# A change to a kernel

A Trainium2 kernel in raw Bass for eight cores. Each change is traced through the code before it is run; then its result is given, and at the end why.

## The inputs

From the reference program:

~~~python
kernel_name = 'mk_seq_preln_d1_jaxref_1024_ed2715'
def setup_inputs(seed: int = 0):
    np.random.seed(seed)
    _w = jnp.asarray
    def _L0_attn_setup():
        import jax, jax.numpy as jnp
        import numpy as np
        B, S, E, H = (2, 2048, 1024, 16)
        D = E // H
        key = jax.random.key(seed)
        ks = jax.random.split(key, 8)
        hidden_states = jax.random.normal(ks[0], (B, S, E), dtype=jnp.float32)
        Wq = jax.random.normal(ks[1], (E, E), dtype=jnp.float32) * 0.02
        Wk = jax.random.normal(ks[2], (E, E), dtype=jnp.float32) * 0.02
        Wv = jax.random.normal(ks[3], (E, E), dtype=jnp.float32) * 0.02
        bq = jnp.zeros((E,), jnp.float32)
        bk = jnp.zeros((E,), jnp.float32)
        bv = jnp.zeros((E,), jnp.float32)
        eye = jnp.eye(E, dtype=jnp.float32)
        Wfq = eye + jax.random.normal(ks[4], (E, E), dtype=jnp.float32) * 0.02
        Wfk = eye + jax.random.normal(ks[5], (E, E), dtype=jnp.float32) * 0.02
        bfq = jnp.zeros((E,), jnp.float32)
        bfk = jnp.zeros((E,), jnp.float32)
        return dict(hidden_states=hidden_states, Wq=Wq, bq=bq, Wk=Wk, bk=bk, Wv=Wv, bv=bv, Wfq=Wfq, bfq=bfq, Wfk=Wfk, bfk=bfk)
    _L0_attn_in = _L0_attn_setup()
    def _L0_ffn_setup():
        import jax, jax.numpy as jnp
        import numpy as np
        HIDDEN = 1024
        INNER = 4096
        def _weight_quant(w):
            scale = 1.0 / jnp.clip(jnp.mean(jnp.abs(w)), 1e-05)
            wq = jnp.clip(jnp.round(w * scale), -1.0, 1.0) / scale
            return w + jax.lax.stop_gradient(wq - w)
        def _act_quant(x):
            scale = 127.0 / jnp.clip(jnp.max(jnp.abs(x), axis=-1, keepdims=True), 1e-05)
            xq = jnp.clip(jnp.round(x * scale), -128.0, 127.0) / scale
            return x + jax.lax.stop_gradient(xq - x)
        def _bitlinear(x, w):
            return jnp.einsum('bsi,oi->bso', _act_quant(x), _weight_quant(w))
        key = jax.random.key(seed)
        k0, k1, k2, k3 = jax.random.split(key, 4)
        x = jax.random.normal(k0, (4, 2048, HIDDEN), dtype=jnp.float32)
        w_gate = jax.random.normal(k1, (INNER, HIDDEN), dtype=jnp.float32) / np.sqrt(HIDDEN)
        w_up = jax.random.normal(k2, (INNER, HIDDEN), dtype=jnp.float32) / np.sqrt(HIDDEN)
        w_down = jax.random.normal(k3, (HIDDEN, INNER), dtype=jnp.float32) / np.sqrt(INNER)
        return {'x': x, 'w_gate': w_gate, 'w_up': w_up, 'w_down': w_down}
    _L0_ffn_in = _L0_ffn_setup()
    _d = {
        "L0_attn_hidden_states": _L0_attn_in["hidden_states"],
        "L0_attn_Wq": _L0_attn_in["Wq"],
        "L0_attn_bq": _L0_attn_in["bq"],
        "L0_attn_Wk": _L0_attn_in["Wk"],
        "L0_attn_bk": _L0_attn_in["bk"],
        "L0_attn_Wv": _L0_attn_in["Wv"],
        "L0_attn_bv": _L0_attn_in["bv"],
        "L0_attn_Wfq": _L0_attn_in["Wfq"],
        "L0_attn_bfq": _L0_attn_in["bfq"],
        "L0_attn_Wfk": _L0_attn_in["Wfk"],
        "L0_attn_bfk": _L0_attn_in["bfk"],
        "L0_ffn_w_gate": _L0_ffn_in["w_gate"],
        "L0_ffn_w_up": _L0_ffn_in["w_up"],
        "L0_ffn_w_down": _L0_ffn_in["w_down"],
    }
    _x0 = _d["L0_attn_hidden_states"]
    _d["L0_attn_hidden_states"] = jax.random.normal(jax.random.fold_in(jax.random.key(seed), 1), (4, 4096, 1024), dtype=_x0.dtype)
    del _x0
    return _d
~~~

## The kernel

This version passes the check below. Parts that the changes do not touch are left out, as marked.

~~~python
import numpy as np
import ml_dtypes
import concourse.bass as bass
import concourse.mybir as mybir
from concourse.bass_utils import run_bass_kernel_spmd
from contextlib import ExitStack
F32 = mybir.dt.float32
F16 = mybir.dt.float16
BF16 = mybir.dt.bfloat16
I32 = mybir.dt.int32
F8 = mybir.dt.float8e4
AX = mybir.AxisListType.X
ALU = mybir.AluOpType
ACTF = mybir.ActivationFunctionType
bfd = ml_dtypes.bfloat16
D = 1024
CH = D // 128
DI = 4096
NPAIR = 8
PSTR = 130
EPS = 1e-5
TQ = 16
TKV = 32
NQ = TQ * 128
ROUND32 = 12582912.0
ROUND16 = 1536.0
DEFER = 5
NE = 8
NWST = 4
NWF = 3
NP1 = 10
LAG = 3
NXF = 6
class Token:
    def __init__(self, name):
        self.name = name
        self.sem = None
        self.val = None
class Program:
    COUNT = {"tensor": "cPE", "vector": "cDV", "scalar": "cAC",
             "gpsimd": "cGP"}
    def __init__(self):
        self.lists = {"tensor": [], "vector": [], "scalar": [], "sync": [],
                      "gpsimd": []}
        self.tokens = {}
        self.count = {}
    def at(self, *name):
        if name not in self.tokens:
            self.tokens[name] = Token(name)
        return self.tokens[name]
    def put(self, eng, fn, after=(), done=None, sem=None):
        by = 16 if sem else 1
        sem = sem or (self.COUNT[eng] if done else None)
        if sem:
            self.count[sem] = self.count.get(sem, 0) + by
        if done:
            tok = self.at(*done)
            assert tok.val is None, done
            tok.sem, tok.val = sem, self.count[sem]
        self.lists[eng].append((fn, tuple(a for a in after if a), sem, by))
    def run(self, eng, e, sems):
        seen = {}
        for fn, after, sem, by in self.lists[eng]:
            need = {}
            for tok in after:
                assert tok.val is not None, tok.name
                if tok.val > seen.get(tok.sem, 0):
                    need[tok.sem] = max(need.get(tok.sem, 0), tok.val)
            seen.update(need)
            need = list(need.items())
            for s, v in need[:-1]:
                e.wait_ge(sems[s], v)
            inst = fn(e)
            if need:
                inst.wait_op(sems[need[-1][0]], need[-1][1], "sem-ge")
            if sem:
                inst.then_inc(sems[sem], by)
def build_nc():
    nc = bass.Bass("TRN2", target_bir_lowering=False,
                   dynamic_dma_scratch_size=1024)
    P = Program()
    at = P.at
    def ext(name, shape, dt=F32):
        return nc.dram_tensor(name, shape, dt, kind="ExternalInput")
    x_own, x_oth = ext("x_own", [NQ, D]), ext("x_oth", [NQ, D])
    w_in = {n: ext(n, [D, D]) for n in ("wk", "wfkT", "wvT", "wq", "wfqT")}
    bk8, bq8 = ext("bk8", [128, CH]), ext("bq8", [128, CH])
    b_in = {n: ext(n, [D]) for n in ("bfk", "bfq", "bv")}
    wg_in, wu_in = ext("wgT", [D, DI]), ext("wuT", [D, DI])
    wd_in = ext("wdT", [DI, D])
    id_b, id_h = ext("id_b", [128, 128], BF16), ext("id_h", [128, 128], F16)
    y_out = nc.dram_tensor("y", [NQ, D], F32, kind="ExternalOutput")
    s_eq = nc.dram_tensor("s_eq", [TQ * D, 128], BF16, kind="Internal")
    s_hq = nc.dram_tensor("s_hq", [2 * DI, 128], BF16, kind="Internal")
    top = [1152]
    def region(size):
        top[0] += size
        assert top[0] <= 229344, top[0]
        return top[0] - size
    def sb(name, n, dt, off):
        return nc.alloc_sbuf_tensor_at(name, [128, n], dt, offset=off)
    rSM = region(4096)
    rWG, rWU, rWC = region(32768), region(32768), region(32768)
    rWV, rXR, rLG = region(16384), region(16384), region(8192)
    rXT, rXH, rVS = region(16384), region(6144), region(4160)
    rBB, rKV, rTM = region(8192), region(2112), region(4096)
    rBV, rEL, rWS = region(4096), region(2048), region(8192 * NWST)
    rHQ = region(4096)
    identb = sb("identb", 128, BF16, rSM)
    identh = sb("identh", 128, F16, rSM + 256)
    ones = sb("ones", 128, F32, rSM + 512)
    b8 = sb("b8", 2 * CH, F32, rSM + 1024)
    cst = sb("cst", 8, F32, rSM + 1088)
    absc = sb("absc", 48, F32, rSM + 1152)
    msum = sb("msum", 16, F32, rSM + 1344)
    bnst = sb("bnst", 4 * 12, F32, rSM + 1408)
    mv = sb("mv", 4 * 2, F32, rSM + 1600)
    rr = sb("rr", 4, F32, rSM + 1632)
    nm = sb("nm", 8, F32, rSM + 1664)
    zk = sb("zk", 2, F32, rSM + 1696)
    rz = sb("rz", 2, F32, rSM + 1728)
    ks = sb("ks", 8, F32, rSM + 1760)
    rden = sb("rden", 16, F32, rSM + 1792)
    bn2 = sb("bn2", 12, F32, rSM + 1856)
    mv2 = sb("mv2", 2, F32, rSM + 1920)
    l2 = sb("l2", 16, F32, rSM + 1952)
    hmx = sb("hmx", 8, F32, rSM + 2016)
    hsc = sb("hsc", 32, F32, rSM + 2176)
    nw = sb("nw", 2, F32, rSM + 2112)
    lnv = sb("lnv", 4, F32, rSM + 2144)
    wnat = sb("wnat", CH * D, BF16, rWG)
    wfT = sb("wfT", CH * D, BF16, rWG + 16384)
    wg8 = sb("wg8", CH * DI, F8, rWG)
    stage = sb("stage", 8 * D, F32, rWU)
    wu8 = sb("wu8", CH * DI, F8, rWU)
    wcq = sb("wcq", CH * D, BF16, rWC)
    wck = sb("wck", CH * D, BF16, rWC + 16384)
    wd8 = sb("wd8", 32 * D, F8, rWC)
    wv = sb("wv", CH * D, BF16, rWV)
    vra = sb("vra", 4 * D, F32, rWC)
    vrb = sb("vrb", 4 * D, F32, rWS)
    hmid = sb("hmid", DI, F32, rWV)
    xr = sb("xr", 4 * D, F32, rXR)
    lg = sb("lg", 2 * D, F32, rLG)
    hqs = sb("hqs", DI, BF16, rLG)
    xTs = [sb(f"xT{k}", D, BF16, o) for k, o in enumerate(
        [rXT, rXT + 2048, rXT + 4096, rXT + 6144, rXT + 8192, rXT + 10240,
         rHQ, rHQ + 2048])]
    eqs = [sb(f"eq{k}", D, BF16, o) for k, o in enumerate(
        [rHQ, rXT + 10240, rXT + 12288, rXT + 14336, rHQ + 2048])]
    NEQ = len(eqs)
    brep = sb("brep", 2 * CH * 128, BF16, rXT + 12288)
    silu = sb("silu", 2 * 512, F32, rXT + 8192)
    hqTa = sb("hqTa", DI, BF16, rXT)
    hqTb = sb("hqTb", DI, BF16, rBB)
    hqTc = sb("hqTc", 2 * D, BF16, rXT + 12288)
    hqTd = sb("hqTd", 2 * D, BF16, rHQ)
    xh = sb("xh", D, BF16, rXH)
    ek = sb("ek", 2 * D, BF16, rXH + 2048)
    aqT = sb("aqT", 2 * D, BF16, rXH)
    aq16 = sb("aq16", D, F16, rXH + 4096)
    vst = sb("vst", 2 * NPAIR * PSTR, BF16, rVS)
    eld = [sb("eld0", D, BF16, rEL), sb("eld1", D, BF16, rVS)]
    bkc = sb("bkc", D, F32, rBB)
    bqc = sb("bqc", D, F32, rBB + 4096)
    kvs = sb("kvs", NPAIR * PSTR, BF16, rKV)
    bvb = sb("bvb", D, F32, rBV)
    tmp = sb("tmp", D, F32, rTM)
    wst = sb("wst", NWST * 2048, F32, rWS)
    xr2 = sb("xr2", 2 * D, F32, rWS + 8192 * (NWST - 1))
    def hqT_at(t, c):
        if t % 3 < 2:
            b = (hqTa, hqTb)[t % 3]
        else:
            b, c = (hqTc, hqTd)[c // 16], c % 16
        return b, c * 128
    def xf(t, a=0, b=D):
        s = t % NXF
        r = xr if s < 4 else xr2
        s = s % 4
        return r[:, s * D + a:s * D + b]
    def xT_of(i):
        return xTs[i if i < NE else (i - NE) % 5]
    def vraw(i):
        return (vra if i < 4 else vrb)[:, (i % 4) * D:(i % 4 + 1) * D]
    sems = {}
    st = ExitStack()
    ps = st.enter_context(nc.psum_tensor("ps", [128, 4096], F32))
    AB = [ps[:, 0:1024], ps[:, 1024:2048]]
    G = [ps[:, 0:512], ps[:, 512:1024]]
    U = [ps[:, 1024:1536], ps[:, 1536:2048]]
    T = ps[:, 2048:2560]
    Tb, Th = T.bitcast(BF16), T.bitcast(F16)
    KB = [ps[:, 2560:3072], ps[:, 3072:3584], ps[:, 3584:4096]]
    def pe(fn, after=(), done=None):
        P.put("tensor", fn, after, done)
    def dv(fn, after=(), done=None):
        P.put("vector", fn, after, done)
    def ac(fn, after=(), done=None):
        P.put("scalar", fn, after, done)
    def gp(fn, after=(), done=None):
        P.put("gpsimd", fn, after, done)
    def sp(sem, out, in_, after=(), done=None):
        P.put("sync", lambda e: e.dma_start(out, in_), after, done, sem)
    def spt(sem, out, in_, after=(), done=None):
        P.put("sync", lambda e: e.dma_start(out, in_, transpose=True), after,
              done, sem)
    def acd(sem, out, in_, after=(), done=None):
        P.put("scalar", lambda e: e.dma_start(out, in_), after, done, sem)
    chunks = []
    wnat3 = wnat[...].rearrange("p (j d) -> p j d", d=D)
    def rows(name, j, dst):
        return (name, j, w_in[name].ap()[j * 128:(j + 1) * 128, :],
                lambda s: s, dst[:, j * D:(j + 1) * D])
    def block(b, h):
        return ("wk", 2 * b + h,
                w_in["wk"].ap()[h * 512:(h + 1) * 512,
                                b * 256:(b + 1) * 256]
                .rearrange("(j p) c -> p j c", p=128),
                lambda s: s.rearrange("p (j c) -> p j c", c=256),
                wnat3[:, 4 * h:4 * h + 4, b * 256:(b + 1) * 256])
    chunks += [rows("wvT", j, wv) for j in range(CH)]
    chunks += [rows("wfkT", j, wfT) for j in range(CH)]
    chunks += [block(b, h) for b in range(4) for h in range(2)]
    for j in range(CH):
        chunks += [rows("wq", j, wnat), rows("wfqT", j, wfT)]
    NV = 24
    chunk_id = {(c[0], c[1]): n for n, c in enumerate(chunks)}
    def cast_of(name, j):
        return at("cast", chunk_id[name, j])
    def slot_of(n):
        return stage[:, (n % 8) * D:(n % 8 + 1) * D]
    def load_chunk(n):
        name, j, src, view, _ = chunks[n]
        sp(f"dS{n % 8}", view(slot_of(n)), src,
           [at("cast", n - 8) if n >= 8 else None], ("chunk", n))
    def on_dve(n):
        return n >= 8 and (n % 2 == 0 if n < NV else n % 4 != 3)
    def cast_chunk(n, engs="va"):
        name, j, _, view, o_ = chunks[n]
        if ("v" if on_dve(n) else "a") not in engs:
            return
        i_ = view(slot_of(n))
        after = [at("chunk", n)]
        if n >= NV:
            after.append(at("BK"))
        if on_dve(n):
            dv(lambda e: e.tensor_copy(o_, i_), after, ("cast", n))
        else:
            ac(lambda e: e.activation(o_, i_, ACTF.Copy, bias=0.0, scale=1.0),
               after, ("cast", n))
    WI = [wg_in, wu_in, wd_in]
    def unit_src(w, u):
        if w < 2:
            c, h = u // 2, u % 2
            return WI[w].ap()[c * 128:(c + 1) * 128, h * 2048:(h + 1) * 2048]
        return wd_in.ap()[u * 256:(u + 1) * 256, :].rearrange(
            "(c p) i -> p c i", p=128)
    def unit_dst(w, u):
        return (wg8, wu8, wd8)[w][:, u * 2048:(u + 1) * 2048]
    units = [(1, w, u) for w in range(2) for u in range(16)]
    own = [(2, w, u) for w in range(2) for u in range(16)]
    for u in range(NP1):
        own[4 * u + 3:4 * u + 3] = [(1, 2, u)]
    units += own
    NA = len(units)
    units += [(1, 2, u) for u in range(NP1, 16)] + [(2, 2, u) for u in range(16)]
    unit_id = {k: n for n, k in enumerate(units)}
    cq_slot = {5 + m: m for m in range(9)}
    slot_len = [4 + (4 if i >= NE else 0) +
                (4 if i in cq_slot or TQ <= i < TKV - DEFER else 0)
                for i in range(TKV - 2)]
    slot_units = {i: [] for i in range(TKV)}
    for n in range(NA):
        want = sum(slot_len[:3]) + (n + 1) * sum(slot_len[3:]) / NA
        slot_units[next(i for i in range(TKV - 2) if sum(
            slot_len[:i + 1]) >= want - 1e-6)].append(n)
    unit_slot = {n: i for i, l in slot_units.items() for n in l}
    NB = len([n for n in range(NA) if unit_slot[n] < NE])
    wslot_of = [2 + n % 2 if n < NB else (n - NB) % NWST if n < NA else
                (n - NA) % NWF for n in range(len(units))]
    before = {}
    for n, s in enumerate(wslot_of):
        earlier = [m for m in range(n) if wslot_of[m] == s]
        before[n] = (at("unit", earlier[-1]) if earlier else
                     at("VE", 2 * s + 5) if s < 2 else None)
    last_x = max(m for m in range(len(units)) if wslot_of[m] == NWST - 1)
    def wslot(n):
        s = wslot_of[n]
        return wst[:, s * 2048:(s + 1) * 2048]
    def unit_load(n, put=None):
        ps_, w, u = units[n]
        dst = wslot(n)
        if w == 2:
            dst = dst.rearrange("p (c i) -> p c i", i=D)
        (put or sp)(f"dW{wslot_of[n]}", dst, unit_src(w, u), [before[n]],
                    ("wld", n))
    def unit_gp(n):
        ps_, w, u = units[n]
        if ps_ == 2:
            b = wslot(n)
            gp(lambda e: e.tensor_scalar(
                b, b, msum[:, 4 + w:5 + w], ROUND32, op0=ALU.mult,
                op1=ALU.add), [at("wld", n), at("scale", w)], ("usc", n))
    def unit_ac(n):
        ps_, w, u = units[n]
        b = wslot(n)
        if ps_ == 1:
            k = 16 * w + u
            ac(lambda e: e.activation(
                b, b, ACTF.Abs, bias=0.0, scale=1.0,
                accum_out=absc[:, k:k + 1]), [at("wld", n)], ("unit", n))
        else:
            o = unit_dst(w, u)
            after = [at("usc", n)]
            if w == 0 and u == 0:
                after += [at("CQ", 8)]
            if w == 1 and u == 0:
                after += [at("cast", len(chunks) - 1),
                          at("cast", len(chunks) - 2)]
            if w == 2 and u == 0:
                after += [at("Q", TQ - 1)]
            ac(lambda e: e.activation(
                o, b, ACTF.Sign, bias=cst[:, 1:2], scale=1.0,
                saturate=False), after, ("unit", n))
    def mean_dv1(w):
        dv(lambda e: e.reduce_sum(msum[:, w:w + 1],
                                  absc[:, 16 * w:16 * w + 16], axis=AX),
           [at("unit", unit_id[1, w, 15])], ("msum", w))
    def mean_pe(w, tfree):
        pe(lambda e: e.matmul(T[:, 0:1], ones[...], msum[:, w:w + 1],
                              start=True, stop=True),
           [at("msum", w), tfree], ("MN", w))
    def mean_dv2(w):
        dv(lambda e: e.tensor_scalar(
            msum[:, 12 + w:13 + w], T[:, 0:1], 1.0 / (D * DI), EPS,
            op0=ALU.mult, op1=ALU.max), [at("MN", w)], ("mean", w))
        dv(lambda e: e.reciprocal(msum[:, 4 + w:5 + w],
                                  msum[:, 12 + w:13 + w]),
           [at("mean", w)], ("scale", w))
        f = 1.0 / 127.0 if w < 2 else 1.0
        dv(lambda e: e.tensor_scalar(
            msum[:, 8 + w:9 + w], msum[:, 12 + w:13 + w], f, None,
            op0=ALU.mult), [at("mean", w)], ("deq", w))
    ffn_units = {}
    n1 = NA
    for t, at_oc in enumerate([(1, 2, 3, 4, 5, 6), (3, 4, 6, 7),
                               (2, 3, 4, 5, 6, 7), (2, 3, 4, 5, 6, 7)]):
        ffn_units[t] = {oc: n1 + k for k, oc in enumerate(at_oc)}
        n1 += len(at_oc)
    assert n1 == len(units)
    mean_at = {unit_slot[unit_id[1, w, 15]] + 1: w for w in range(2)}
    def xsrc(i):
        t, src = (i, x_oth) if i < TQ else (i - TQ, x_own)
        return src.ap()[t * 128:(t + 1) * 128, :]
    slot_q = {i: i - TQ for i in range(TQ, TKV - DEFER)}
    late_q = list(range(TQ - DEFER, TQ))
    item_no = [0]
    bank_free = [at("VR", 0), at("VR", 1)]
    item_bank = {}
    def item(key, lhs, rhs, after, done, freed, bank=None):
        b = item_no[0] % 2 if bank is None else bank
        item_no[0] += 1
        item_bank[key] = b
        for h in range(2):
            for c in range(CH):
                l_, r_ = lhs(c), rhs(c, h)
                pe(lambda e, h=h, c=c, l_=l_, r_=r_: e.matmul(
                    AB[b][:, 512 * h:512 * h + 512], l_, r_,
                    start=(c == 0), stop=(c == CH - 1)),
                   (list(after) + [bank_free[b]])
                   if h == 0 and c == 0 else (),
                   done if h == 1 and c == CH - 1 else None)
        bank_free[b] = freed
    def w_rhs(w):
        return lambda c, h: w[:, c * D + 512 * h:c * D + 512 * h + 512]
    def x_lhs(i):
        x = xT_of(i)
        return lambda c: x[:, c * 128:c * 128 + 128]
    def bank4(i):
        return ps[:, 1024 * i:1024 * i + 512].bitcast(BF16)
    def pe_xt4(i):
        for c in range(CH):
            pe(lambda e, c=c: e.transpose(
                bank4(i)[:, c * 128:(c + 1) * 128],
                xh[:, c * 128:(c + 1) * 128], identb[...]),
               [at("XH", i), at("ids")] if c == 0 else (),
               ("XT", i) if c == CH - 1 else None)
    def pe_v4(i, j):
        for h in range(2):
            pe(lambda e, h=h: e.matmul(
                ps[:, 1024 * i + 512 * h:1024 * i + 512 * h + 512],
                xT_of(i)[:, j * 128:j * 128 + 128],
                wv[:, j * D + 512 * h:j * D + 512 * h + 512],
                start=(j == 0), stop=(j == CH - 1)),
               [at("XTe", i), cast_of("wvT", j)] if h == 0 else (),
               ("V", i) if h == 1 and j == CH - 1 else None)
    x_in = [9.9, 12.9, 16.3, 21.1]
    w_in_at = [9.8, 11.4, 14.6, 16.2, 19.4, 21.0, 22.6, 24.2]
    order4 = [(x_in[i] - 1.4, i, -1) for i in range(4)]
    order4 += [(max(x_in[i], w_in_at[j]), i, j) for i in range(4)
               for j in range(CH)]
    for _, i, j in sorted(order4):
# ... lines 404 to 407 left out
    def brep_lhs(k):
        return lambda c: brep[:, k * D + c * 128:k * D + c * 128 + 128]
    t_free = [at("VR", 2)]
    def pe_xt(i):
        for c in range(CH):
            pe(lambda e, c=c: e.transpose(
                Tb[:, c * 128:(c + 1) * 128], xh[:, c * 128:(c + 1) * 128],
                identb[...]),
               [at("XH", i), at("ids"), t_free[0]] if c == 0 else (),
               ("XT", i) if c == CH - 1 else None)
        t_free[0] = at("XTe", i)
    def pe_kv(i):
        s = i % 2
        for pr in range(NPAIR):
            o = KB[pr // 3][:, PSTR * (pr % 3):PSTR * (pr % 3) + 129]
            pe(lambda e, pr=pr, o=o: e.matmul(
                o, ek[:, s * D + pr * 128:s * D + pr * 128 + 128],
                vst[:, s * 1040 + pr * PSTR:s * 1040 + pr * PSTR + 129],
                start=(i == 0 and pr % 3 == 0),
                stop=(i == TKV - 1 and pr in (2, 5, 7))),
               [at("VC", i), at("VR", 2), at("VR", 3)] if pr == 0 else (),
               ("KV", i) if pr == NPAIR - 1 else None)
    def pe_k(i):
        item(("K", i), x_lhs(i), w_rhs(wck),
             [at("XTe", i), at("CKe", 7), at("CKe", 6)], ("K", i),
             at("TK", i))
    def pe_v(i):
        item(("V", i), x_lhs(i), w_rhs(wv),
             [at("XTe", i)], ("V", i), at("VR" if i < NE else "VC", i))
    def pe_q(t, bank=None):
        item(("Q", t), x_lhs(TQ + t), w_rhs(wcq), [at("CQe", 7)], ("Q", t),
             at("TQ", t), bank)
    def pe_cq(m):
        if m < 8:
            item(("CQ", m), lambda c: wnat[:, c * D + m * 128:
                                           c * D + m * 128 + 128],
                 w_rhs(wfT), [cast_of("wq", 7), cast_of("wfqT", 7)],
                 ("CQ", m), at("CQe", m))
        else:
            item(("CQ", 8), brep_lhs(1), w_rhs(wfT), [at("brep", 1)],
                 ("CQ", 8), at("CQe", 8))
    pe_xt(4)
    for i in range(4, NE):
# ... lines 451 to 463 left out
    for i in range(TKV):
# ... lines 465 to 473 left out
        if i == TKV - 1:
            pe_q(late_q[0])
        elif i:
            pe_k(i + 1)
        pe_kv(i)
        if NE <= i + 2 < TKV:
            pe_xt(i + 2)
    pe_q(late_q[1])
    def pe_ctx(t, part, bank, free):
        prs = range(3 * part, min(3 * part + 3, NPAIR))
        for k, pr in enumerate(prs):
            pe(lambda e, k=k, pr=pr: e.matmul(
                bank[:, PSTR * k:PSTR * k + PSTR],
                eld[t % 2][:, pr * 128:pr * 128 + 128],
                kvs[:, pr * PSTR:pr * PSTR + PSTR],
                start=(k == 0), stop=(pr in (2, 5, 7))),
               [at("eld", t), at("kvs", 0), at("kvs", 2), free]
               if k == 0 else (),
               ("ctx", t, part) if pr in (2, 5, 7) else None)
    def pe_at(t):
        for c in range(CH):
            pe(lambda e, c=c: e.transpose(
                Th[:, c * 128:(c + 1) * 128], aq16[:, c * 128:(c + 1) * 128],
                identh[...]),
               [at("aq16", t), t_free[0]] if c == 0 else (),
               ("AT", t) if c == CH - 1 else None)
        t_free[0] = at("aqT", t)
    def pe_down(t, h):
        for c in range(32):
            b, o = hqT_at(t, c)
            pe(lambda e, c=c, b=b, o=o: e.matmul(
                KB[1 + h], b[:, o:o + 128],
                wd8[:, c * D + 512 * h:c * D + 512 * h + 512],
                start=(c == 0), stop=(c == 31)),
               [at("hqT", t, c // 16), at("unit", unit_id[2, 2, c // 2]),
                at("y", t - 1, h) if t else at("cm", LAG, 1 + h)],
               ("down", t, h) if c == 31 else None)
    for p in range(3):
        pe_ctx(0, p, KB[p], None)
    pe_q(late_q[2])
    pe_q(late_q[3], 0)
    pe_q(late_q[4], 1)
    pe_at(0)
    gfree = {0: [at("TQ", late_q[3])], 1: [at("TQ", late_q[3])]}
    ufree = {0: [at("TQ", late_q[4])], 1: [at("TQ", late_q[4])]}
    def pe_half(t, oc, out, w8, after, done):
        a = aqT[:, (t % 2) * D:(t % 2 + 1) * D]
        for c in range(CH):
            pe(lambda e, c=c: e.matmul(
                out, a[:, c * 128:c * 128 + 128],
                w8[:, c * DI + 512 * oc:c * DI + 512 * oc + 512],
                start=(c == 0), stop=(c == CH - 1)),
               after if c == 0 else (), done if c == CH - 1 else None)
    WL = unit_id[2, 1, 15]
    def ctx_bank(t, part):
        return KB[part] if t <= LAG else (KB[0], T, KB[0])[part]
    for t in range(TQ):
        for oc in range(8):
            b = oc % 2
            pe_half(t, oc, G[b], wg8,
                    gfree[b] + [at("aqT", t), at("unit", WL)], ("G", t, oc))
            pe_half(t, oc, U[b], wu8, ufree[b], ("U", t, oc))
            gfree[b], ufree[b] = [at("silu", t, oc)], [at("h", t, oc)]
            if t == 1 and oc == 2:
                mean_pe(2, t_free[0])
                t_free[0] = at("mean", 2)
            if t + 1 < TQ and oc == 0:
                pe_ctx(t + 1, 0, ctx_bank(t + 1, 0), at("cm", t, 2))
                if t + 1 <= LAG:
                    pe_ctx(t + 1, 1, KB[1], None)
                    pe_ctx(t + 1, 2, KB[2], None)
                else:
                    pe_ctx(t + 1, 1, T, t_free[0])
                    t_free[0] = at("cm", t + 1, 1)
            if LAG < t + 1 < TQ and oc == 1:
                pe_ctx(t + 1, 2, KB[0], at("cm", t + 1, 0))
            if t + 1 < TQ and oc == 6:
                pe_at(t + 1)
        if t >= LAG:
            pe_down(t - LAG, 0)
            pe_down(t - LAG, 1)
    for t in range(TQ - LAG, TQ):
        pe_down(t, 0)
        pe_down(t, 1)
    def load_x(i):
        s = i % 4
        sp(f"dX{s}", xr[:, s * D:(s + 1) * D], xsrc(i),
           [at("XH", i - 4) if i >= 4 else None], ("x", i))
    def load_bias(n, dst, done):
        sp("dC" + n, dst[...], b_in[n].ap().rearrange("(a d) -> a d", a=1)
           .broadcast_to([128, D]), (), done)
    sp("dC0", identb[...], id_b.ap())
    load_x(0)
    load_x(1)
    load_chunk(0)
    load_chunk(1)
    load_x(2)
    load_chunk(2)
    load_chunk(3)
    load_x(3)
    sp("dC0", identh[...], id_h.ap(), (), ("ids",))
    for n in range(4, 8):
        load_chunk(n)
    for i in range(4, NE):
        load_x(i)
    sp("dC2", b8[:, 0:CH], bk8.ap())
    sp("dC2", b8[:, CH:2 * CH], bq8.ap(), (), ("b8",))
    for n in range(8, NV):
        load_chunk(n)
# ... lines 583 to 585 left out
    def load_xf(t):
        if t < 4:
            free = at("XH", TKV - 4 + t)
        elif t < NXF:
            free = at("unit", last_x)
        else:
            free = at("yst", t - NXF)
        s = t % NXF
        sp(f"dX{s}" if s < 4 else f"dF{s}", xf(t), xsrc(TQ + t), [free],
           ("x2in", t))
    for i in range(TKV):
# ... lines 597 to 602 left out
        if 4 <= i < TKV - 4:
            load_x(i + 4)
        elif i >= TKV - 4:
            load_xf(i + 4 - TKV)
        for n in slot_units[i]:
            unit_load(n)
    def load_eld(t):
        free = (at("ctx", t - 2, 2) if t >= 2 else
                (at("KV", TKV - 1) if t == 1 else None))
        spt(f"dL{t % 2}", eld[t % 2][...], s_eq.ap()[t * D:(t + 1) * D, :],
            [at("eqs", t), free], ("eld", t))
    def store_y(t):
        sp(f"dY{t % NXF}", y_out.ap()[t * 128:(t + 1) * 128, :], xf(t),
           [at("y", t, 0), at("y", t, 1)], ("yst", t))
    def hq_out(t):
        for h in range(2):
            move_hq(t, h)
    def hq_back(t):
        for h in range(2):
            load_hq(t, h)
    def move_hq(t, h):
        r = s_hq.ap()[(t % 2) * DI + 2048 * h:(t % 2) * DI + 2048 * h + 2048, :]
        sp(f"dH{h}", r.rearrange("(c n) k -> n c k", n=128),
           hqs[:, 2048 * h:2048 * h + 2048].rearrange(
               "p (c k) -> p c k", k=128),
           [at("hq", t, 2 * h), at("hq", t, 2 * h + 1),
            at("hqT", t - 2, h) if t >= 2 else None], ("hst", t, h))
    def load_hq(t, h):
        r = s_hq.ap()[(t % 2) * DI + 2048 * h:(t % 2) * DI + 2048 * h + 2048, :]
        b, o = hqT_at(t, 16 * h)
        spt(f"dG{h}", b[:, o:o + 2048], r,
            [at("hst", t, h), at("down", t - 3, 1) if t >= 3 else None,
             at("Q", TQ - 1), at("EQ", TQ - 2)] +
            [at("eqs", TQ - 1 - k) for k in range(NEQ)], ("hqT", t, h))
    load_eld(0)
    for n in range(NA, NA + NWF):
        unit_load(n)
    load_eld(1)
# ... lines 641 to 658 left out
    def dv_stats(i):
        s = i % 4
        x = xr[:, s * D:(s + 1) * D]
        for h in range(2):
            dv(lambda e, h=h: e.bn_stats(
                bnst[:, s * 12 + 6 * h:s * 12 + 6 * h + 6],
                x[:, 512 * h:512 * h + 512]), [at("x", i)], ("bn", i, h))
        dv(lambda e: e.bn_aggr(mv[:, 2 * s:2 * s + 2],
                               bnst[:, s * 12:s * 12 + 12]),
           [at("bn", i, 0), at("bn", i, 1)], ("mv", i))
    def ac_r(i):
        s = i % 4
        ac(lambda e: e.activation(
            lnv[:, s:s + 1], mv[:, 2 * s + 1:2 * s + 2], ACTF.Ln,
            bias=cst[:, 0:1], scale=1.0), [at("mv", i), at("memset")],
           ("lnv", i))
        ac(lambda e: e.activation(
            rr[:, s:s + 1], lnv[:, s:s + 1], ACTF.Exp, bias=0.0,
            scale=-0.5), [at("lnv", i)], ("r", i))
    def dv_xh(i):
        s = i % 4
        dv(lambda e: e.tensor_scalar(
            xh[...], xr[:, s * D:(s + 1) * D], mv[:, 2 * s:2 * s + 1],
            rr[:, s:s + 1], op0=ALU.subtract, op1=ALU.mult),
           [at("r", i), at("XT", i - 1) if i else None], ("XH", i))
    def dv_xte(i):
        b = bank4(i) if i < 4 else Tb
        dv(lambda e: e.tensor_copy(xT_of(i)[...], b),
           [at("XT", i)], ("XTe", i))
    def dv_logits(key, o, bias, after, done):
        b = AB[item_bank[key]]
        dv(lambda e: e.tensor_tensor(o, b, bias[...], op=ALU.add),
           after, done)
    def dv_max(o, col, after, done):
        dv(lambda e: e.reduce_max(nm[:, col:col + 1], o, axis=AX,
                                  negate=True), after, done)
    def dv_tk(i):
        o = lg[:, 0:D]
        dv_logits(("K", i), o, bkc,
                  [at("K", i), at("BKe"), at("EK", i - 1) if i else None],
                  ("TK", i))
        dv_max(o, i % 2, [at("TK", i)], ("MK", i))
# ... lines 701 to 707 left out
    def dv_tq(t):
        o, free = lq_at[t]
        dv_logits(("Q", t), o, bqc, [at("Q", t), at("CQe", 8)] + free,
                  ("TQ", t))
    def dv_mq(t):
        dv_max(lq_at[t][0], 2 + t % 6,
               [at("TQ", t), at("EQ", t - 6) if t >= 6 else None],
               ("MQ", t))
    def dv_rz(i):
        s = i % 2
        dv(lambda e: e.reciprocal(rz[:, s:s + 1], zk[:, s:s + 1]),
           [at("EK", i)], ("rz", i))
    def dv_cqe(m):
        b = AB[item_bank[("CQ", m)]]
        if m < 8:
            dv(lambda e: e.tensor_copy(wcq[:, m * D:(m + 1) * D], b),
               [at("CQ", m), at("VE", m // 2)], ("CQe", m))
        else:
            dv(lambda e: e.tensor_tensor(bqc[...], bqc[...], b, op=ALU.add),
               [at("CQ", m), at("bfq")], ("CQe", m))
    def dv_brep(k):
        dv(lambda e: e.tensor_copy(
            brep[:, k * D:(k + 1) * D].rearrange("p (c m) -> p c m", m=128),
            b8[:, k * CH:(k + 1) * CH].rearrange("p (c m) -> p c m", m=1)
            .broadcast_to([128, CH, 128])), [at("b8")], ("brep", k))
    def evac(put, o, i_, after, done):
        if put == "v":
            dv(lambda e: e.tensor_copy(o, i_), after, done)
        else:
            ac(lambda e: e.activation(o, i_, ACTF.Copy, bias=0.0, scale=1.0),
               after, done)
    def v_raw(i):
        b = (ps[:, 1024 * i:1024 * i + 1024] if i < 4 else
             AB[item_bank[("V", i)]])
        evac("v" if i == 2 else "a", vraw(i), b, [at("V", i)], ("VR", i))
    def cke(m):
        evac("v" if m % 2 == 0 else "a", wck[:, m * D:(m + 1) * D],
             AB[item_bank[("CK", m)]], [at("CK", m)], ("CKe", m))
    def dv_in(i):
        dv_stats(i)
        ac_r(i)
        dv_xh(i)
# ... lines 750 to 788 left out
    dv(lambda e: e.tensor_tensor(bkc[...], bkc[...], AB[item_bank["BK"]],
                                 op=ALU.add),
       [at("BK"), at("bfk")], ("BKe",))
    dv_tk(0)
# ... lines 793 to 815 left out
    def kvs_evac(put, name):
        banks = (0,) if name == 0 else (1, 2)
        for b in banks:
# ... lines 819 to 822 left out
            for h in range(2):
# ... lines 824 to 826 left out
                put(kv[p0:p0 + 64, :, 128 + h:129 + h],
                    pv[p0:p0 + 64, :, 128:129],
                    ("kvs", b) if h and b in (0, 2) else None)
    kvs_evac(lambda o, i_, done: dv(
        lambda e: e.tensor_copy(o, i_), [at("KV", TKV - 1)], done), 0)
    dv_mq(late_q[0])
    dv_tq(late_q[1])
    def dv_ctx(t, part, bank):
# ... lines 835 to 842 left out
        dv(lambda e: e.tensor_tensor(
# ... lines 844 to 847 left out
           [at("rden", t, part)], ("cm", t, part))
        dv(lambda e: e.tensor_tensor(x2, x2, o, op=ALU.add),
           [at("cm", t, part), at("xb", t)], ("x2", t, part))
    def rsqrt(y, t):
        v, q = nw[:, 0:1], nw[:, 1:2]
        dv(lambda e: e.tensor_scalar(v, mv2[:, 1:2], EPS, None, op0=ALU.add),
           [at("mv2", t)], ("nw", t, 0))
        dv(lambda e: e.tensor_scalar(
            q.bitcast(I32), v.bitcast(I32), 1, None,
            op0=ALU.logical_shift_right), [at("nw", t, 0)], ("nw", t, 1))
        dv(lambda e: e.tensor_scalar(
            y.bitcast(I32), q.bitcast(I32), -1.0, float(0x5f3759df),
            op0=ALU.mult, op1=ALU.add), [at("nw", t, 1)], ("nw", t, 2))
        for k in range(3):
            dv(lambda e: e.scalar_tensor_tensor(
                q, y, v, y, op0=ALU.mult, op1=ALU.mult),
               [at("nw", t, 3 * k + 2)], ("nw", t, 3 * k + 3))
            dv(lambda e: e.tensor_scalar(
                q, q, -0.5, 1.5, op0=ALU.mult, op1=ALU.add),
               [at("nw", t, 3 * k + 3)], ("nw", t, 3 * k + 4))
            dv(lambda e: e.tensor_tensor(y, y, q, op=ALU.mult),
               [at("nw", t, 3 * k + 4)],
               ("nw", t, 3 * k + 5) if k < 2 else ("r2", t))
    def dv_ln2a(t):
        x2 = xf(t)
        xall = [at("x2", t, p) for p in range(3)]
        for h in range(2):
            dv(lambda e, h=h: e.bn_stats(
                bn2[:, 6 * h:6 * h + 6], x2[:, 512 * h:512 * h + 512]),
               xall, ("bn2", t, h))
        dv(lambda e: e.bn_aggr(mv2[...], bn2[...]),
           [at("bn2", t, 0), at("bn2", t, 1)], ("mv2", t))
        dv(lambda e: e.tensor_scalar(
            tmp[...], x2, mv2[:, 0:1], None, op0=ALU.subtract),
           [at("mv2", t), at("aq16", t - 1) if t else None], ("xc", t))
    def dv_ln2b(t):
        if t:
            s = 8 * (t % 2)
            rsqrt(l2[:, s:s + 1], t)
    def dv_ln2c(t):
        s = 8 * (t % 2)
        dv(lambda e: e.tensor_reduce(
            l2[:, s + 1:s + 2], tmp[...], axis=AX, op=ALU.max,
            apply_absolute_value=True), [at("xc", t)], ("mx2", t))
        dv(lambda e: e.tensor_scalar(
            l2[:, s + 2:s + 3], l2[:, s + 1:s + 2], l2[:, s:s + 1], EPS,
            op0=ALU.mult, op1=ALU.max), [at("mx2", t), at("r2", t)],
           ("mxr", t))
        dv(lambda e: e.reciprocal(l2[:, s + 3:s + 4], l2[:, s + 2:s + 3]),
# ... lines 897 to 905 left out
    def ac_aq(t):
        s = 8 * (t % 2)
        ac(lambda e: e.activation(
            aq16[...], tmp[...], ACTF.Copy, bias=ROUND16,
            scale=l2[:, s + 4:s + 5]),
           [at("f2", t), at("AT", t - 1) if t else None], ("aq16", t))
    def dv_aqt(t):
        s = t % 2
        dv(lambda e: e.tensor_scalar(
            aqT[:, s * D:(s + 1) * D], Th, -ROUND16, None, op0=ALU.add),
           [at("AT", t)], ("aqT", t))
    for p in range(3):
# ... lines 918 to 928 left out
    def dv_y(t, h):
        x2 = xf(t, 512 * h, 512 * h + 512)
        if h == 0:
            d = 8 * (t % 4)
            dv(lambda e: e.tensor_scalar(
                hsc[:, d + 3:d + 4], hsc[:, d + 1:d + 2], msum[:, 10:11],
                None, op0=ALU.mult), [at("hc", t), at("deq", 2)],
               ("dsc", t))
        dv(lambda e: e.scalar_tensor_tensor(
            x2, KB[1 + h], hsc[:, 8 * (t % 4) + 3:8 * (t % 4) + 4], x2,
            op0=ALU.mult, op1=ALU.add),
           [at("down", t, h), at("dsc", t)], ("y", t, h))
    def dv_h(t, oc):
# ... lines 942 to 950 left out
        if oc % 2:
            dv(lambda e: e.tensor_reduce(
                hmx[:, s2 + k:s2 + k + 1], hmid[:, D * k:D * k + D],
                axis=AX, op=ALU.max, apply_absolute_value=True),
               [at("h", t, oc), at("h", t, oc - 1)], ("hmx", t, k))
    def dv_hscale(t):
        s, s2 = 8 * (t % 4), 4 * (t % 2)
        dv(lambda e: e.tensor_reduce(hsc[:, s:s + 1], hmx[:, s2:s2 + 4],
                                     axis=AX, op=ALU.max),
           [at("hmx", t, 3)], ("hm", t))
        dv(lambda e: e.tensor_scalar(
            hsc[:, s + 1:s + 2], hsc[:, s:s + 1], EPS, 1.0 / 127.0,
            op0=ALU.max, op1=ALU.mult), [at("hm", t)], ("hc", t))
        dv(lambda e: e.reciprocal(hsc[:, s + 2:s + 3], hsc[:, s + 1:s + 2]),
           [at("hc", t)], ("hs", t))
    for t in range(TQ):
        for oc in range(8):
            dv_h(t, oc)
            if t == 1 and oc == 1:
                mean_dv1(2)
                mean_dv2(2)
# ... lines 972 to 992 left out
    def ac_ek(i):
        ac(lambda e: e.activation(
            ek[:, (i % 2) * D:(i % 2 + 1) * D], lg[:, 0:D], ACTF.Exp,
            bias=nm[:, i % 2:i % 2 + 1], scale=1.0,
            accum_out=zk[:, i % 2:i % 2 + 1]),
           [at("MK", i), at("KV", i - 2) if i >= 2 else None], ("EK", i))
    def ac_ve(i):
        s = i % 2
        b = vraw(i) if i < NE else AB[item_bank[("V", i)]]
        ac(lambda e: e.activation(
            vst[:, s * 1040:(s + 1) * 1040]
            .rearrange("p (c k) -> p c k", k=PSTR)[:, :, 0:128],
            b.rearrange("p (c k) -> p c k", k=128), ACTF.Copy, bias=0.0,
            scale=rz[:, s:s + 1]),
           [at("VR" if i < NE else "V", i), at("rz", i),
            at("KV", i - 2) if i >= 2 else None],
           ("VE", i))
        ac(lambda e: e.activation(
            vst[:, s * 1040:(s + 1) * 1040]
            .rearrange("p (c k) -> p c k", k=PSTR)[:, :, 128:129],
            rz[:, s:s + 1].rearrange("p (c k) -> p c k", c=1)
            .broadcast_to([128, NPAIR, 1]), ACTF.Copy, bias=0.0, scale=1.0),
           (), ("VC", i))
    def ac_eq(t):
        k = t % NEQ
        ac(lambda e: e.activation(
            eqs[k][...], lq_at[t][0], ACTF.Exp,
            bias=nm[:, 2 + t % 6:3 + t % 6], scale=1.0),
           [at("MQ", t), at("eqs", t - NEQ) if t >= NEQ else at("CQ", 8)],
           ("EQ", t))
        acd(f"dE{k}", s_eq.ap()[t * D:(t + 1) * D, :].rearrange(
            "(c n) k -> n c k", n=128),
            eqs[k][...].rearrange("p (c k) -> p c k", k=128),
            [at("EQ", t)], ("eqs", t))
# ... lines 1027 to 1044 left out
    kvs_evac(lambda o, i_, done: ac(
        lambda e: e.activation(o, i_, ACTF.Copy, bias=0.0, scale=1.0),
        [at("KV", TKV - 1), at("memset")], done), 2)
    ac_eq(late_q[0])
    ac(lambda e: e.activation(lnv[:, 0:1], mv2[:, 1:2], ACTF.Ln,
                              bias=cst[:, 0:1], scale=1.0),
       [at("mv2", 0)], ("lnv2",))
    ac(lambda e: e.activation(l2[:, 0:1], lnv[:, 0:1], ACTF.Exp, bias=0.0,
                              scale=-0.5), [at("lnv2")], ("r2", 0))
    ac_aq(0)
    for t in late_q[1:]:
        ac_eq(t)
    def ac_silu(t, oc):
        s = 8 * (t % 2)
        ac(lambda e: e.activation(
            silu[:, (oc % 2) * 512:(oc % 2) * 512 + 512], G[oc % 2],
            ACTF.Silu, bias=0.0, scale=l2[:, s + 5:s + 6]),
           [at("G", t, oc), at("sgu", t, 0),
            at("h", t, oc - 2) if oc >= 2 else
            at("h", t - 1, oc + 6) if t else
            (at("eqs", late_q[0]) if oc else at("Q", late_q[2]))],
           ("silu", t, oc))
    def ac_hq(t, g):
        ac(lambda e: e.activation(
            hqs[:, g * D:(g + 1) * D], hmid[:, g * D:(g + 1) * D],
            ACTF.Copy, bias=-ROUND32, scale=1.0),
           [at("hr", t, g)] + ([at("hst", t - 1, g // 2)] if t else
                               [at("EQ", TQ - 4), at("EQ", TQ - 2)]),
           ("hq", t, g))
    for t in range(TQ):
        us = ffn_units.get(t, {})
        early = 0 < t <= LAG
        for oc in range(8):
            if early and oc < 2:
                ac_hq(t - 1, 2 * oc)
                if oc == 0:
# ... lines 1081 to 1085 left out
            else:
                ac_silu(t, oc)
            if t + 1 < TQ and oc == 5:
                ac_aq(t + 1)
            if oc in us:
                unit_ac(us[oc])
                if us[oc] + NWF < len(units):
                    unit_load(us[oc] + NWF, acd)
        if t >= LAG:
            for g in range(4):
                ac_hq(t, g)
    def gp_xb(t):
        gp(lambda e: e.tensor_tensor(xf(t), xf(t), bvb[...], op=ALU.add),
           [at("x2in", t), at("biases")], ("xb", t))
    def gp_hr(t, g):
        o = hmid[:, g * D:(g + 1) * D]
        k = 8 * (t % 4) + 2
        gp(lambda e: e.tensor_scalar(
            o, o, hsc[:, k:k + 1], ROUND32, op0=ALU.mult, op1=ALU.add),
           [at("hs", t)], ("hr", t, g))
    for i in range(TKV):
# ... lines 1107 to 1121 left out
    for n in names:
        sems[n] = st.enter_context(nc.semaphore(n))
# ... lines 1124 to 1129 left out
    st.close()
    return nc
def _layouts(inputs):
    def f32(n):
        return np.asarray(inputs[n], np.float32)
    hs = f32("L0_attn_hidden_states")
    B, S, _ = hs.shape
# ... lines 1137 to 1155 left out
    for c in range(2 * B):
# ... lines 1157 to 1159 left out
        m["x_oth"] = np.ascontiguousarray(hs[b, (1 - h) * half:(2 - h) * half])
        maps.append(m)
    return maps
def kernel(**inputs):
    nc = build_nc()
    res = run_bass_kernel_spmd(nc, _layouts(inputs), core_ids=list(range(8)))
    B, S, E = inputs["L0_attn_hidden_states"].shape
    out = np.empty((B, S, E), np.float32)
    half = S // 2
    for c in range(2 * B):
        b, h = c // 2, c % 2
        out[b, h * half:(h + 1) * half] = res.results[c]["y"]
    return out
~~~

## The check

Each version is built for the chip and then run in the instruction-level simulator with its race detector on. The run must end, and the outputs must be finite and agree with the reference within bounds. A version can fail by a data race, a semaphore race, a deadlock, NaN or inf, wrong values, a read of memory that it has not written, or a refusal by the build. The simulator fills memory that was never written with NaN and refuses most reads of bytes that still belong to an earlier tile. The race detector takes semaphore waits and drains, with what follows from them, as order. Queue order serves between TensorE's matmuls and transposes, except in the row-tile case below; on another engine it does not order a compute instruction's write after an earlier compute instruction's read, whatever the distance. It also counts as data races, when nothing orders them, two engines on one PSUM bank and 32-partition quadrant, reads included; two matmuls from different row tiles of one tiling mode into one bank and quadrant; and two Pool instructions in which different Q7 cores both read or both write the same 16 partitions, the cores being counted from each operand's start partition. A wait on an engine's compute instruction covers its earlier compute instructions. Most reads of SBUF or PSUM bytes last written under another tensor's name are refused, padding included.

## Change 1, to the kernel above

~~~diff
--- before.py
+++ after.py
@@ -29,6 +29,7 @@
 NWST = 4
 NWF = 3
 NP1 = 10
+NRET = 3
 LAG = 3
 NXF = 6
 class Token:
@@ -99,13 +100,14 @@
         return top[0] - size
     def sb(name, n, dt, off):
         return nc.alloc_sbuf_tensor_at(name, [128, n], dt, offset=off)
-    rSM = region(4096)
+    rSM = region(4352)
     rWG, rWU, rWC = region(32768), region(32768), region(32768)
     rWV, rXR, rLG = region(16384), region(16384), region(8192)
     rXT, rXH, rVS = region(16384), region(6144), region(4160)
     rBB, rKV, rTM = region(8192), region(2112), region(4096)
     rBV, rEL, rWS = region(4096), region(2048), region(8192 * NWST)
     rHQ = region(4096)
+    rJK = rSM + 2304
     identb = sb("identb", 128, BF16, rSM)
     identh = sb("identh", 128, F16, rSM + 256)
     ones = sb("ones", 128, F32, rSM + 512)
@@ -167,6 +169,8 @@
     bvb = sb("bvb", D, F32, rBV)
     tmp = sb("tmp", D, F32, rTM)
     wst = sb("wst", NWST * 2048, F32, rWS)
+    keep = [sb("keep0", 4 * 2048, F32, rWG), sb("keep1", 4 * 2048, F32, rWU)]
+    junk = sb("junk", 2048, F8, rJK)
     xr2 = sb("xr2", 2 * D, F32, rWS + 8192 * (NWST - 1))
     def hqT_at(t, c):
         if t % 3 < 2:
@@ -258,8 +262,9 @@
             "(c p) i -> p c i", p=128)
     def unit_dst(w, u):
         return (wg8, wu8, wd8)[w][:, u * 2048:(u + 1) * 2048]
-    units = [(1, w, u) for w in range(2) for u in range(16)]
-    own = [(2, w, u) for w in range(2) for u in range(16)]
+    units = [(1, w, u) for w in (1, 0) for u in range(16)]
+    kept = list(range(16 - NRET, 16))
+    own = [(2, w, u) for w in (1, 0) for u in kept + list(range(16 - NRET))]
     for u in range(NP1):
         own[4 * u + 3:4 * u + 3] = [(1, 2, u)]
     units += own
@@ -277,22 +282,42 @@
             slot_len[:i + 1]) >= want - 1e-6)].append(n)
     unit_slot = {n: i for i, l in slot_units.items() for n in l}
     NB = len([n for n in range(NA) if unit_slot[n] < NE])
-    wslot_of = [2 + n % 2 if n < NB else (n - NB) % NWST if n < NA else
-                (n - NA) % NWF for n in range(len(units))]
+    wslot_of, k = [], 0
+    for n, (ps_, w, u) in enumerate(units):
+        if w < 2 and u in kept:
+            wslot_of.append(None)
+        elif n < NB:
+            wslot_of.append(2 + n % 2)
+        else:
+            if n == NA:
+                k = 0
+            wslot_of.append(k % (NWST if n < NA else NWF))
+            k += 1
     before = {}
     for n, s in enumerate(wslot_of):
+        if s is None:
+            continue
         earlier = [m for m in range(n) if wslot_of[m] == s]
         before[n] = (at("unit", earlier[-1]) if earlier else
                      at("VE", 2 * s + 5) if s < 2 else None)
     last_x = max(m for m in range(len(units)) if wslot_of[m] == NWST - 1)
     def wslot(n):
         s = wslot_of[n]
+        if s is None:
+            k = units[n][2] - 16 + NRET
+            return keep[units[n][1]][:, k * 2048:(k + 1) * 2048]
         return wst[:, s * 2048:(s + 1) * 2048]
+    ready = {0: [at("CQ", 8)], 1: [at("cast", len(chunks) - 1),
+                                   at("cast", len(chunks) - 2)]}
     def unit_load(n, put=None):
         ps_, w, u = units[n]
         dst = wslot(n)
         if w == 2:
             dst = dst.rearrange("p (c i) -> p c i", i=D)
+        if wslot_of[n] is None:
+            if ps_ == 1:
+                sp(f"dR{w}{u}", dst, unit_src(w, u), ready[w], ("wld", n))
+            return
         (put or sp)(f"dW{wslot_of[n]}", dst, unit_src(w, u), [before[n]],
                     ("wld", n))
     def unit_gp(n):
@@ -301,23 +326,28 @@
             b = wslot(n)
             gp(lambda e: e.tensor_scalar(
                 b, b, msum[:, 4 + w:5 + w], ROUND32, op0=ALU.mult,
-                op1=ALU.add), [at("wld", n), at("scale", w)], ("usc", n))
+                op1=ALU.add),
+                [at("unit", unit_id[1, w, u]) if wslot_of[n] is None else
+                 at("wld", n), at("scale", w)], ("usc", n))
+    last_junk = [None]
     def unit_ac(n):
         ps_, w, u = units[n]
         b = wslot(n)
         if ps_ == 1:
             k = 16 * w + u
+            o = junk[...] if wslot_of[n] is None else b
             ac(lambda e: e.activation(
-                b, b, ACTF.Abs, bias=0.0, scale=1.0,
-                accum_out=absc[:, k:k + 1]), [at("wld", n)], ("unit", n))
+                o, b, ACTF.Abs, bias=0.0, scale=1.0,
+                accum_out=absc[:, k:k + 1], saturate=False),
+               [at("wld", n), last_junk[0] if wslot_of[n] is None else None],
+               ("unit", n))
+            if wslot_of[n] is None:
+                last_junk[0] = at("unit", n)
         else:
             o = unit_dst(w, u)
             after = [at("usc", n)]
-            if w == 0 and u == 0:
-                after += [at("CQ", 8)]
-            if w == 1 and u == 0:
-                after += [at("cast", len(chunks) - 1),
-                          at("cast", len(chunks) - 2)]
+            if w < 2 and u == 16 - NRET:
+                after += ready[w]
             if w == 2 and u == 0:
                 after += [at("Q", TQ - 1)]
             ac(lambda e: e.activation(
@@ -524,7 +554,7 @@
                 w8[:, c * DI + 512 * oc:c * DI + 512 * oc + 512],
                 start=(c == 0), stop=(c == CH - 1)),
                after if c == 0 else (), done if c == CH - 1 else None)
-    WL = unit_id[2, 1, 15]
+    WL = max(unit_id[2, w, u] for w in range(2) for u in range(16))
     def ctx_bank(t, part):
         return KB[part] if t <= LAG else (KB[0], T, KB[0])[part]
     for t in range(TQ):
~~~

### Trace

1. Hunks in order.
- `NRET = 3`: new constant.
- `rSM` grows from 4096 to 4352; every later region moves up 256 bytes.
- `rJK = rSM + 2304`: offset for `junk`.
- `keep0` (F32, 32768 bytes at `rWG`), `keep1` (at `rWU`), `junk` (F8, 2048 bytes).
- `units`: order w = 1 then 0; pass 2 takes `kept` = 13, 14, 15 first, then 0..12.
- `wslot_of`: None for kept units of w < 2; a counter `k` for the rest from `NB` on; `before` skips None.
- `wslot`: kept units sit in `keep[w]` at slot k = u − 13; `ready` dictionary.
- `unit_load`: kept units load once, in pass 1, on new semaphores `dR{w}{u}`, after `ready[w]`.
- `unit_gp`: kept units wait on their pass-1 `unit` token.
- `unit_ac`: pass-1 Abs of kept units writes `junk`, chained by `last_junk`; `ready[w]` moves to u = 13 of pass 2.
- `WL`: the last pass-2 unit of w 0/1.

2. Space. Old sum: 1152 + 4096 + 98304 + 40960 + 26688 + 14400 + 38912 + 4096 = 228608. New total 228864 ≤ 229344. `hsc` ends at 2176 + 128 = 2304 and `junk` covers 2304..4352, exactly the rest of `rSM`. The 256-byte shift keeps all alignments.

3. Do the in-place Sign casts overlap raw data not yet read? Pass 2, w = 1: `keep1` slots cover bytes 0..8192 (u=13), 8192..16384 (u=14), 16384..24576 (u=15). Destinations in `wu8`: u=13 at 26624, 14 at 28672, 15 at 30720..32768, all in the unused fourth slot. Then u=0 writes bytes 0..2048, over the slot of u=13, and later units overwrite further kept slots: u=0..3 over slot 0, u=4..7 over slot 1, u=8..11 over slot 2, u=12 at 24576.

4. Is that overwrite ordered after the earlier ScalarE read? The Sign of u=13 reads slot 0 on ScalarE; the Sign of u=0 writes it on ScalarE. The check does not take queue order for a write after a read on that engine, so a semaphore chain is needed. Sign (2,1,0) waits only on `at("usc", n)`; the Pool op waits on `at("wld", n)` and `at("scale", w)`; the load waits on `before[n]`, the `unit` token of the previous user of the same wst slot. A wait on a ScalarE token covers earlier ScalarE instructions only up to that token.

5. Numbers. `units` 0..15 are (1,1,u), 16..31 are (1,0,u). `own` begins (2,1,13), (2,1,14), (2,1,15), (1,2,0), (2,1,0), (2,1,1), (2,1,2), (1,2,1): n = 32..39, so (2,1,0) is n = 36. With NWST = 4 rotation over non-kept units, going back from n=36: 35, then 28, 27, 26, 25 (29..34 are kept). Four places back is n = 26, so `before[36]` = unit 26, earlier than the Sign at n=32. That chain does not cover it.

6. Other chains. Slots: `slot_len` is 4 for i = 0..4, 8 for 5..7, 12 for 8..13, 8 for 14, 15, 12 for 16..26, 8 for 27..29. Sum of i ≥ 3: 8 + 24 + 72 + 16 + 132 + 24 = 276; NA = 74; step 3.73. Cumulative: 20 (i=4), 44 (7), 116 (13), 124 (14), 132 (15), 144 (16), 156 (17). want(n) = 12 + 3.73(n+1): n=31 gives 131.4 (slot 15); n=32 135.1, n=33 138.8, n=34 142.5 (slot 16); n=35 146.3, n=36 150.0, n=37 153.7 (slot 17). So Sign 32 is in slot 16 and Sign 36 in slot 17. Between them ScalarE runs `ac_ek`, which waits on `MK` from VectorE; `dv_tk(i)` waits on `at("EK", i - 1)`. If EK of one tile follows Sign 32 on the ScalarE list and EK of the next tile precedes Sign 36, the chain EK → TK → MK → EK closes the hazard. The ScalarE loop (lines 1027 to 1044) is left out; whether Sign 32 precedes that EK is not printed.

7. Same question later. Slot 1 (Sign 33) is overwritten by (2,1,4), n=41; `before[41]` = unit 37 > 33, closed. Slot 2 likewise. For w = 0: own index 16 + inserts. Originals after the first three come in threes: positions 4-6 (u0-2), 8-10, 12-14, 16-18 (u9-11), 20 (u12), 21 (0,13), 22 (0,14), 23 insert, 24 (0,15), 25 (0,0). So (2,0,13) is n=53, (2,0,0) is n=57. Non-kept back from 57: 55, 52, 51, 50, 49; four back is 50, before 53. Slots: want(53) = 213.4, want(57) = 228.3; cumulative 204 (21), 216 (22), 228 (23), 240 (24). Sign 53 is in slot 22, Sign 57 in slot 24; a full EK round trip lies between, which closes it.

8. The n=32/36 pair, again. With units placed at a fixed point of each ScalarE slot, exactly one EK (call it EK j) lies between, if all units come at one point. EK j waits MK j, TK j, which waits EK j−1, before Sign 32. TK j also waits PE K j. Other ScalarE waits between: `VE` waits `rz` which waits `EK`; rz j waits on EK j, which is after Sign 32, and if VE j precedes Sign 36 the chain Sign 32 → EK j → rz j → VE j → Sign 36 closes it. With any fixed position of units in the slot, a full cycle lies between: either EK then VE (closed by rz), or VE j then EK j+1: EK j+1 waits `KV j−1` and MK only. `ac_eq` adds a same-engine wait: `acd` waits `at("EQ", t)`, a ScalarE token, in slots 16 and up. An EQ issued after Sign 32 and waited on before Sign 36 closes it too. `ac_r` also waits on its own `lnv` token each tile, which covers all earlier ScalarE compute; one such pair lies in the cycle between these two Signs. That closes it for any fixed placement, as 32 is first of its slot and 36 second of the next.

9. Deadlock from `ready` on the sync queue. Kept loads of w=1 are n=13..15: want 64.2, 67.9, 71.7, slots 9, 9, 10 (cumulative 56, 68, 80). They wait on the last two casts, 38 and 39. The casts feed `pe_cq`, whose `cq_slot` starts at slot 5, so they complete earlier, and their loads must be issued on sync before then. Loads n=29..31 (slots 14, 15, 15) wait `CQ` 8 at slot 13. CQ 8 in slot 13 needs x tiles issued earlier than the sync slot-14 block (`load_x(18)` precedes it). No cycle appears.

10. WAR of keep loads. `keep1` over `stage`: casts 38 (DVE) and 39 (ScalarE, 39 % 4 = 3) cover earlier casts on both engines; earlier stage DMAs complete before their casts. `keep0` over `wnat`/`wfT`: `CQ` 8 on PE covers earlier matmuls.

11. Names and readers. Pool reads `keep` written by DMA under `keep`; Sign reads `keep`. PE reads `wg8`, `wu8`, all 16 units written under those names, waited by `WL` = n=73, the last Sign on ScalarE. Scale: `mean_at` gives slot 11 for w=1 and 16 for w=0, before first uses at 16 and 22. Pool in-place on kept waits the Abs read. `junk` WAW is chained; it is never read. Abs into F8 with `accum_out`: the Trainium skill's "ScalarE activation tables: per-element evaluation and per-set limits" says the accumulator adds fp32 results, so the sum is not rounded to fp8; values near 0.03 stay finite. New semaphores: six, gathered in lines left out. NB: want ≤ 44 gives n ≤ 7, unaffected by kept units; `last_x` still finds slot 3.

12. Weighing. No fault is certain. The riskiest access is Sign (2,1,0) writing bytes 0..2048 of `wu8` over `keep1` slot 0, closed by the self-wait `[at("lnv", i)]` in `ac_r` or the `EQ` wait, in an order partly left out. The forecast is a pass.

Verdict before the run: it passes the check (chance of passing: 72 in 100).

### Result

The version passed the check. It also gave the right result on a Trainium2 chip.

## Why change 1 passed

A near version failed with a semaphore race:

~~~text
SemaphoreRace: Activation (I-6982) waits for semaphore $123 dR1 >= 16, which can be met by SP (I-7823) (incremented it to 16) and also by SP (I-7826) (incremented it to 48): on hardware the wait may pass after either.
~~~

From that version to this one:

~~~diff
--- before.py
+++ after.py
@@ -317,5 +317,5 @@
         if wslot_of[n] is None:
             if ps_ == 1:
-                sp(f"dR{w}", dst, unit_src(w, u), ready[w], ("wld", n))
+                sp(f"dR{w}{u}", dst, unit_src(w, u), ready[w], ("wld", n))
             return
         (put or sp)(f"dW{wslot_of[n]}", dst, unit_src(w, u), [before[n]],
@@ -330,4 +330,5 @@
                 [at("unit", unit_id[1, w, u]) if wslot_of[n] is None else
                  at("wld", n), at("scale", w)], ("usc", n))
+    last_junk = [None]
     def unit_ac(n):
         ps_, w, u = units[n]
@@ -339,5 +340,8 @@
                 o, b, ACTF.Abs, bias=0.0, scale=1.0,
                 accum_out=absc[:, k:k + 1], saturate=False),
-               [at("wld", n)], ("unit", n))
+               [at("wld", n), last_junk[0] if wslot_of[n] is None else None],
+               ("unit", n))
+            if wslot_of[n] is None:
+                last_junk[0] = at("unit", n)
         else:
             o = unit_dst(w, u)
~~~

The kept units of one weight, u = 13, 14, 15, load into three different slots of `keep[w]`, and all three loads wait on the same `ready[w]`. Nothing makes one finish before the next is issued, so they can be in flight together.

The ordinary loads share `dW{slot}` safely because `before[n]` holds each one until the slot's previous user is done. The kept loads have no such chain.

In the near version the three shared `dR{w}`, with counts 16, 32 and 48. The message shows this: the ScalarE wait `dR1 >= 16` could be met by I-7823 (16) or I-7826 (48), likely the loads of u = 13 and u = 15. The Trainium skill's "DMA: Bandwidth & Descriptors" gives the rule: each DMA engine posts its own +1, so a later DMA can fill the count before the earlier one has landed, and each in-flight buffer that is waited on alone needs its own semaphore. The message and the page agree.

`sp(f"dR{w}{u}", ...)` closes the race: six semaphores, each raised once, to 16.

The `last_junk` chain orders the six Abs writes to `junk`, which are all on ScalarE. The message does not name it, and no run shown here leaves out only that chain.

The trace in hindsight. Step 11 calls n=73 "the last Sign on ScalarE"; it is the last one of w = 0 and 1, and the Signs into `wd8` come later, which does not matter to `WL`. Steps 3 to 8 and step 10 closed the `keep` overlaps, and step 11 closed the `junk` chain. The semaphore risk was never posed: step 11 only counted "New semaphores: six" and did not ask whether three loads behind one `ready[w]` share a count. Step 12 ranked Sign (2,1,0) riskiest instead.

Step 6 left open the order in the left-out ScalarE loop, and steps 7 and 8 assumed a fixed unit position there. Step 9 assumed the left-out sync order, and step 11 the left-out placement of `mean_at` and the semaphore list. The pass settles that the detector found that Sign write ordered and that no `ready` wait deadlocks. It does not show which chain orders the write.

To carry over. When a change adds DMA loads that bypass the slot-reuse wait and share one gate, check that each load that can be in flight together with another and is waited on alone has its own semaphore. A wait at 16 on a semaphore that such loads share does not say which load has landed.
